# Hyperbolic graph layer, then sparse edge messages with GELU and layer norm

A Trainium2 kernel in Tile, and a series of changes to it. Each change is traced through the code, then its result is given.

After the set-up, a loop runs `layer0` over 22 row blocks: SyncE loads `aT`, TensorE multiplies it with `y`, and `keys` and `extract` find the nonzero columns of the block from its signs. `layer0_end` turns the block results into `x1`, `x1T`, `s_nm`, `gd` and the DRAM `table`, in two chunks of blocks. The message loop gathers `table` rows with GpSimd DMAs, adds the part that the one-hot matrix `R` selects, applies Gelu and sums into a PSUM bank, and `node` and `finish` do the update and both norms. Overflow and consistency checks on the counts choose a dense path in `tc.If`. Tile dependencies, slot release in `stream`, `small`, `edge`, `fin` and the PSUM pool `ps`, and a few `issue_after` blocks order the engines.

## The inputs

The reference program's inputs, by name, type and shape:

~~~text
x: float32 [2708, 128]
adj: float32 [2708, 2708]
L0_gnn_W: float32 [128, 128]
L1_gnn_msg_w: float32 [128, 256]
L1_gnn_msg_b: float32 [128]
L1_gnn_upd_w: float32 [128, 256]
L1_gnn_upd_b: float32 [128]
L1_gnn_ln_w: float32 [128]
L1_gnn_ln_b: float32 [128]
~~~

## The kernel

This version passes the check below.

~~~python
from contextlib import ExitStack
import numpy as np
import concourse.bass as bass
import concourse.tile as tile
from concourse import mybir
from concourse.masks import make_identity
from concourse._compat import with_exitstack
F32 = mybir.dt.float32
U32 = mybir.dt.uint32
BF16 = mybir.dt.bfloat16
I32 = mybir.dt.int32
AF = mybir.ActivationFunctionType
OP = mybir.AluOpType
AX = mybir.AxisListType
P = 128
BALL_EPS = 1e-5
MIN_NORM = 1e-15
DEN_EPS = 1e-10
LN_EPS = 1e-5
MAGIC = 1597463007.0
FAR = 6.103033
BREAKS = (11, 18)
CHUNKS = [(0, 16), (16, 22)]
GROUPS = [(0, 8), (8, 6), (14, 4), (18, 2), (20, 2)]
EARLY = 8
SPLIT = 16
RING = 7
def group_of(b):
    if b == 0:
        return [
            [(0, 1, 8), (1, 2, 8)],
            [(2, 4, 8), (4, 6, 4), (6, 8, 4)],
            [(8, 10, 4), (10, 12, 4), (12, 14, 4), (14, 16, 4)],
            [(16, 19, 4), (19, 22, 4)],
        ]
    s = [4, 2, 2, 1] if b == 1 else [2, 1, 1, 1] if b < 9 else [1] * 4
    return [[(0, 4, s[0]), (4, 8, s[1]), (8, 16, s[2]), (16, 22, s[3])]]
TILES = [6, 6, 5, 3, 8, 7, 5, 5, 4, 4, 4, 4, 4, 3, 3, 4, 3, 3, 3, 3, 3, 3, 3, 2, 1]
LATE = [0, 0, 0, 3, 2, 3, 2, 2, 1, 1, 2, 2, 2, 1, 1, 2, 1, 1, 2, 1, 2, 2, 2, 1, 1]
SPAN = 8192.0
def lists():
    out, t, c = [], 0, 0
    for b in range(22):
        for groups in group_of(b):
            n, late = TILES[len(out)], LATE[len(out)]
            wa = 8 * sum(g[2] for g in groups if g[0] < SPLIT)
            wb = 8 * sum(g[2] for g in groups if g[0] >= SPLIT)
            wa, wb = wa + 8 * (wa > 0), wb + 8 * (wb > 0)
            out.append((b, groups, c, wa, wb, t, n, late))
            t += n
            c += wa + wb
    return out, t, c
@with_exitstack
def hyperbolic_then_message_kernel(
    ctx: ExitStack,
    tc: tile.TileContext,
    adj: bass.AP,
    adj_t: bass.AP,
    x_nm: bass.AP,
    x_t: bass.AP,
    pack: bass.AP,
    table: bass.AP,
    out: bass.AP,
):
    nc = tc.nc
    N, D = adj.shape[0], P
    assert N % 2 == 0
    NB = (N + P - 1) // P
    NP = NB * P
    rows = [min(P, N - b * P) for b in range(NB)]
    full = NB if rows[-1] == P else NB - 1
    LISTS, NT, NC = lists()
    CMAX = max(v[3] + v[4] for v in LISTS)
    NL = len(LISTS)
    TMAX = max(TILES)
    const = ctx.enter_context(tc.tile_pool(name="const", bufs=1))
    big = ctx.enter_context(tc.tile_pool(name="big", bufs=1))
    sc = ctx.enter_context(tc.tile_pool(name="sc", bufs=1))
    ps = ctx.enter_context(tc.tile_pool(name="ps", bufs=2, space=bass.MemoryType.PSUM))
    pk = const.tile([P, pack.shape[1]], F32, name="pk")
    nc.scalar.dma_start(pk, pack)
    w0_sb, wT, rowvec, o = pk[:, :D], pk[:, D : 5 * D].rearrange("p (i d) -> p i d", d=D), {}, 5 * D
    for name in ("ub", "lw", "lb", "mbr"):
        rowvec[name] = pk[:, o : o + D]
        o += D
    mb, dg = pk[:, o : o + 1], pk[:, o + 1 : o + 1 + NB]
    xT = big.tile([P, NP], F32, name="xT")
    x_sb = big.tile([P, NB, D], F32, name="x_sb")
    for q, (to, of) in enumerate(((xT, x_t), (x_sb.rearrange("p b d -> p (b d)"), x_nm))):
        for h in range(2):
            s = slice(h * NP // 2, (h + 1) * NP // 2)
            nc.sync.dma_start(to[:, s], of[:, s])
    ident = const.tile([P, P], F32, name="ident")
    make_identity(nc, ident)
    ones = const.tile([P, P], F32, name="ones")
    nc.gpsimd.memset(ones, 1.0)
    nhalf = const.tile([P, 1], F32, name="nhalf")
    nc.gpsimd.memset(nhalf, -0.5)
    ones_b = const.tile([P, P], BF16, name="ones_b")
    nc.gpsimd.memset(ones_b, 1.0)
    tri = const.tile([P, P], BF16, name="tri")
    nc.gpsimd.affine_select(
        tri, ones_b, pattern=[[1, P]], compare_op=OP.is_gt, fill=0.0, base=0, channel_multiplier=-1
    )
    loose = dict(allow_small_or_imprecise_dtypes=True)
    iota = const.tile([P, TMAX * P], F32, name="iota")
    nc.gpsimd.iota(iota, pattern=[[1, TMAX * P]], base=0, channel_multiplier=0, **loose)
    iotaN = const.tile([P, P], F32, name="iotaN")
    nc.gpsimd.tensor_scalar(iotaN, iota[:, :P], float(N), 1.0, op0=OP.mult, op1=OP.add)
    nc.gpsimd.tensor_scalar_add(iota, iota, 0.5)
    place = const.tile([P, TMAX], F32, name="place")
    nc.gpsimd.iota(place, pattern=[[P, TMAX]], base=1, channel_multiplier=1, **loose)
    nc.gpsimd.tensor_scalar(place, place, SPAN, float(SPLIT * P), op0=OP.mult, op1=OP.add)
    zs = []
    for i in range(2):
        z = const.tile([P, CMAX + 1], F32, name=f"z{i}")
        nc.gpsimd.iota(z[:, 0:1], pattern=[[0, 1]], base=0, channel_multiplier=1, **loose)
        nc.gpsimd.tensor_scalar(z[:, 0:1], z[:, 0:1], float(N), 1.0, op0=OP.mult, op1=OP.add)
        zs.append(z)
    key = const.tile([P, SPLIT], I32, name="key")
    nc.gpsimd.iota(key, pattern=[[-1, SPLIT]], base=127 + 23, channel_multiplier=0)
    nc.vector.tensor_scalar(key, key, 23, None, op0=OP.logical_shift_left)
    kd = const.tile([P, SPLIT, P], BF16, name="kd")
    nc.gpsimd.affine_select(
        kd,
        key.bitcast(F32).unsqueeze(2).to_broadcast([P, SPLIT, P]),
        pattern=[[0, SPLIT], [-1, P]],
        compare_op=OP.is_equal,
        fill=0.0,
        base=0,
        channel_multiplier=1,
    )
    mrow = const.tile([1, 4, P], BF16, name="mrow")
    nc.gpsimd.iota(mrow, pattern=[[0, 4], [-1, P]], base=P, channel_multiplier=0, **loose)
    R = big.tile([P, NT, P], F32, name="R")
    J = const.tile([P, NT], U32, name="J")
    V = const.tile([P, NT], F32, name="V")
    rid = const.tile([P, NT], F32, name="rid")
    top = const.tile([P, NC], F32, name="top")
    limit = const.tile([P, NT], F32, name="limit")
    nc.gpsimd.memset(limit, N - 1.0)
    for _, _, _, wa, wb, t0, n, late in LISTS:
        if n > late:
            nc.gpsimd.memset(limit[:, t0 : t0 + n - late], SPLIT * P - 1.0)
    deg = const.tile([P, NL, 3], F32, name="deg")
    nc.gpsimd.memset(deg, 0.0)
    oe = const.tile([P, NL, 2], F32, name="oe")
    signs = const.tile([P, NB], F32, name="signs")
    poss = const.tile([P, NL], F32, name="poss")
    cap = const.tile([P, NL], F32, name="cap")
    least = const.tile([P, NL], F32, name="least")
    for l, (_, _, _, wa, wb, _, n, late) in enumerate(LISTS):
        nc.gpsimd.memset(cap[:, l : l + 1], float(n * P))
        nc.gpsimd.memset(least[:, l : l + 1], float((n - late) * P if wa and wb else 0))
    of_block = {b: [l for l, v in enumerate(LISTS) if v[0] == b] for b in range(NB)}
    def gather(o, src, at):
        nc.gpsimd.indirect_dma_start(
            out=o, out_offset=None, in_=src, in_offset=bass.IndirectOffsetOnAxis(ap=at, axis=0)
        )
    mx = big.tile([P, NB, D], F32, name="mx")
    y = big.tile([P, NB, D + 2], F32, name="y")
    nom = big.tile([P, NB, D + 2], F32, name="nom")
    def bank(name, bufs=2):
        return ps.tile([P, 512], F32, name=name, bufs=bufs)
    def flat(t):
        return t.rearrange("p b d -> p (b d)")
    def wide(t, n):
        return t.unsqueeze(1).to_broadcast([P, n, D])
    count = [0]
    def cols(n):
        count[0] += 1
        return sc.tile([P, n], F32, name=f"c{count[0]}")
    def rsqrt(v, n, pool=None):
        if pool is None:
            h, t, o = cols(n).bitcast(I32), cols(n), cols(n)
        else:
            h = pool.tile([P, n], I32, name="rh")
            t = pool.tile([P, n], F32, name="rt")
            o = pool.tile([P, n], F32, name="ro")
        nc.vector.tensor_scalar(h, v.bitcast(I32), 1, None, op0=OP.arith_shift_right)
        nc.vector.tensor_scalar(o.bitcast(I32), h, -1.0, MAGIC, op0=OP.mult, op1=OP.add)
        for _ in range(3):
            nc.vector.tensor_mul(t, o, o)
            nc.vector.scalar_tensor_tensor(t, t, -0.5, v, op0=OP.mult, op1=OP.mult)
            nc.vector.scalar_tensor_tensor(o, t, 1.5, o, op0=OP.add, op1=OP.mult)
        return o
    def root(ss, n):
        a, o = cols(n), cols(n)
        nc.vector.tensor_scalar_max(a, ss, MIN_NORM * MIN_NORM)
        q = rsqrt(a, n)
        nc.vector.tensor_mul(o, a, q)
        return o, q
    def artanh(v, n):
        z, zz, p, a, b = (cols(n) for _ in range(5))
        nc.vector.tensor_scalar_min(z, v, 1.0 - BALL_EPS)
        nc.vector.tensor_scalar(a, z, -1.0, 1.0, op0=OP.mult, op1=OP.add)
        nc.vector.reciprocal(a, a)
        nc.vector.scalar_tensor_tensor(b, z, 1.0, a, op0=OP.add, op1=OP.mult)
        nc.scalar.activation(b, b, AF.Ln)
        nc.vector.tensor_mul(zz, z, z)
        nc.vector.tensor_scalar_mul(p, zz, 1.0 / 15)
        for k in (13, 11, 9, 7, 5, 3):
            nc.vector.scalar_tensor_tensor(p, p, 1.0 / k, zz, op0=OP.add, op1=OP.mult)
        nc.vector.scalar_tensor_tensor(p, p, 1.0, z, op0=OP.add, op1=OP.mult)
        nc.vector.scalar_tensor_tensor(p, z, 0.25, p, op0=OP.is_lt, op1=OP.mult)
        nc.vector.scalar_tensor_tensor(a, z, 0.25, b, op0=OP.is_ge, op1=OP.mult)
        nc.vector.scalar_tensor_tensor(p, a, 0.5, p, op0=OP.mult, op1=OP.add)
        return p
    def touch(func, after):
        nc.scalar.activation(cols(1), after[:, 0:1], func)
    stream = ctx.enter_context(tc.tile_pool(name="stream", bufs=2))
    small = ctx.enter_context(tc.tile_pool(name="small", bufs=2))
    edge = ctx.enter_context(tc.tile_pool(name="edge", bufs=2))
    fin = ctx.enter_context(tc.tile_pool(name="fin", bufs=2))
    ss_x, ss_m = cols(NB), cols(NB)
    touch(AF.Ln, ones)
    quads = [(g, min(4, NB - g)) for g in range(0, NB, 4)]
    for g, n in quads:
        mp = bank("kx")
        for k in range(n):
            s = slice((g + k) * P, (g + k + 1) * P)
            nc.tensor.matmul(mp[:, k * P : (k + 1) * P], lhsT=xT[:, s], rhs=w0_sb, start=True, stop=True)
        setup = nc.scalar.copy(flat(mx[:, g : g + n, :]), mp[:, : n * P])
        t = small.tile([P, 4, D], F32, name="work", bufs=3)
        nc.vector.tensor_mul(t[:, :n, :], mx[:, g : g + n, :], mx[:, g : g + n, :])
        nc.vector.tensor_reduce(ss_m[:, g : g + n], t[:, :n, :], axis=AX.X, op=OP.add)
    for b in range(NB):
        t = small.tile([P, D], F32, name="junk")
        setup = nc.scalar.activation(t, x_sb[:, b, :], AF.Square, accum_out=ss_x[:, b : b + 1])
    xn, xq = root(ss_x, NB)
    ax = artanh(xn, NB)
    nc.vector.tensor_mul(ax, ax, xq)
    touch(AF.Tanh, ax)
    mxn, mxq = root(ss_m, NB)
    a, th, u, v, c = (cols(NB) for _ in range(5))
    nc.vector.tensor_mul(a, ax, mxn)
    nc.scalar.activation(u, a, AF.Exp, scale=-2.0)
    nc.scalar.activation(th, a, AF.Tanh)
    nc.vector.tensor_scalar_add(v, u, 1.0)
    nc.vector.reciprocal(v, v)
    nc.vector.tensor_mul(v, v, v)
    nc.vector.scalar_tensor_tensor(v, u, 4.0, v, op0=OP.mult, op1=OP.mult)
    nc.vector.tensor_scalar_max(v, v, BALL_EPS)
    nc.vector.reciprocal(v, v)
    nc.vector.tensor_mul(c, th, mxq)
    nc.vector.scalar_tensor_tensor(c, v, 2.0, c, op0=OP.mult, op1=OP.mult)
    nc.vector.memset(y[:, :, D + 1 : D + 2], 1.0)
    nc.vector.tensor_scalar(y[:, :, D], v, 2.0, -1.0, op0=OP.mult, op1=OP.add)
    for g, n in quads:
        nc.vector.tensor_mul(
            y[:, g : g + n, :D], mx[:, g : g + n, :], c[:, g : g + n].unsqueeze(2).to_broadcast([P, n, D])
        )
    ss, ssp = cols(NB), cols(NB)
    def layer0(b):
        aT = stream.tile([P, NB, P], F32, name="aT")
        nc.sync.dma_start(aT, adj_t[b])
        sgn = stream.tile([P, NB, P], BF16, name="sgn", bufs=1)
        nc.scalar.activation(sgn, aT, AF.Sign, accum_out=signs[:, b : b + 1])
        op = bank("mp")
        for j in range(NB):
            if j in BREAKS:
                yield
            nc.tensor.matmul(
                op[:, : D + 2], lhsT=aT[:, j, :], rhs=y[:, j, :], start=(j == 0), stop=(j == NB - 1)
            )
        nc.vector.scalar_tensor_tensor(
            nom[:, b, :], y[:, b, :], dg[:, b : b + 1], op[:, : D + 2], op0=OP.mult, op1=OP.add
        )
        v, t = nom[:, b, :D], small.tile([P, D], F32, name="junk")
        nc.scalar.activation(t, v, AF.Square, accum_out=ss[:, b : b + 1])
        t = small.tile([P, D], F32, name="junk_p", bufs=1)
        nc.vector.scalar_tensor_tensor(
            t, v, 0.0, v, op0=OP.max, op1=OP.mult, accum_out=ssp[:, b : b + 1]
        )
        yield sgn
    def keys(l, sgn):
        b, groups, c0, wa, wb, *_ = LISTS[l]
        w = len(groups) * P
        kp = bank("kx")
        nc.tensor.matmul(
            kp[:, :w], lhsT=ones_b[0:1, :], rhs=mrow.rearrange("p g m -> p (g m)")[:, :w], start=True, stop=False
        )
        for i, (j0, j1, _) in enumerate(groups):
            for j in range(j0, j1):
                q = j if j0 < SPLIT else j - SPLIT + 10
                nc.tensor.matmul(
                    kp[:, i * P : (i + 1) * P], lhsT=sgn[:, j, :], rhs=kd[:, q, :], start=False,
                    stop=(i == len(groups) - 1 and j == j1 - 1),
                )
        c = c0 + 8 * (wa > 0)
        for i, (_, _, S) in enumerate(groups):
            seg = kp[:, i * P : (i + 1) * P].rearrange("p (m s) -> p s m", s=S)
            for s in range(S):
                nc.vector.max(top[:, c : c + 8], seg[:, s, :])
                c += 8
        t = small.tile([P, 4 * P], BF16, name="junk_s", bufs=1)
        nc.scalar.activation(t[:, :w], kp[:, :w], AF.Sign, accum_out=poss[:, l : l + 1])
    EXP = 0x7F800000
    def extract(l):
        b, groups, c0, wa, wb, t0, n, late = LISTS[l]
        C = wa + wb
        def tmp(name, dt=F32, w=CMAX):
            return small.tile([P, w], dt, name=name)[:, :C]
        tk = top[:, c0 : c0 + C]
        u0, u1 = 8 * (wa > 0), C - 8 * (wb > 0)
        lead, rest = tmp("lead"), tmp("rest")
        nc.vector.tensor_scalar(
            lead.bitcast(I32)[:, u0:u1], tk.bitcast(I32)[:, u0:u1], EXP, None, op0=OP.bitwise_and
        )
        nc.vector.tensor_tensor(rest[:, u0:u1], tk[:, u0:u1], lead[:, u0:u1], op=OP.subtract)
        if wa:
            nc.vector.max(tk[:, 0:8], rest[:, 8:wa])
        if wb:
            nc.vector.max(tk[:, C - 8 : C], rest[:, wa : C - 8])
        m = tmp("m")
        parts = [(k, s) for k, s in ((0, slice(0, wa)), (1, slice(wa, C))) if s.stop > s.start]
        for k, s in parts:
            nc.vector.tensor_scalar(
                m[:, s], tk[:, s], 256.0, None, op0=OP.is_ge, op1=OP.add, accum_out=deg[:, l, k + 1 : k + 2]
            )
        whole = tmp("whole", I32)
        nc.scalar.copy(whole, tk)
        op = bank("sel", 1)
        db = small.tile([P, 3], BF16, name="db")
        nc.scalar.copy(db, deg[:, l, :])
        nc.tensor.matmul(op[:, 0:2], lhsT=tri, rhs=db[:, 1:3], start=True, stop=False)
        nc.tensor.matmul(op[:, 0:2], lhsT=ones_b, rhs=db[:, 0:2], start=False, stop=True)
        nc.scalar.copy(oe[:, l, :], op[:, 0:2])
        mid = small.tile([P, 2], F32, name="mid")
        nc.vector.scalar_tensor_tensor(mid, op[:, 0:2], -2.0, deg[:, l, 1:3], op0=OP.mult, op1=OP.subtract)
        for k, _ in parts:
            first = n - late if k and wa else 0
            dl = deg[:, l, k + 1 : k + 2]
            for k0 in range(first, n, 4):
                k1 = min(n, k0 + 4)
                r0 = small.tile([P, 4 * P], F32, name="work", bufs=3)[:, : (k1 - k0) * P]
                nc.scalar.activation(r0, iota[:, k0 * P : k1 * P], AF.Abs, scale=2.0, bias=mid[:, k : k + 1])
                o = flat(R[:, t0 + k0 : t0 + k1, :])
                if k and wa:
                    nc.vector.scalar_tensor_tensor(o, r0, dl, o, op0=OP.is_lt, op1=OP.add)
                else:
                    nc.vector.tensor_scalar(o, r0, dl, None, op0=OP.is_lt)
        yield
        scan, code = tmp("scan"), tmp("code")
        bits, low = tmp("bits", I32), tmp("low", I32)
        nc.vector.tensor_scalar(
            bits, tk.bitcast(I32), 16, 0x7F80, op0=OP.logical_shift_right, op1=OP.bitwise_and
        )
        nc.vector.tensor_scalar(low, whole, 255, None, op0=OP.bitwise_and)
        for k, s in parts:
            nc.vector.tensor_tensor_scan(scan[:, s], m[:, s], m[:, s], oe[:, l, k : k + 1], op0=OP.add, op1=OP.max)
            nc.vector.scalar_tensor_tensor(
                code[:, s], bits[:, s], 17281.0 + 768 * k, low[:, s], op0=OP.subtract, op1=OP.add
            )
        z = zs[l % 2][:, : C + 1]
        nc.vector.scalar_tensor_tensor(z[:, 1:], scan, SPAN, code, op0=OP.mult, op1=OP.add)
        F = small.tile([P, TMAX], U32, name="F", bufs=3)
        step = 512 // (C + 1)
        for k0 in range(0, n, step):
            k1 = min(n, k0 + step)
            w = k1 - k0
            t = slice(t0 + k0, t0 + k1)
            sp = bank("sel", 1)[:, : w * (C + 1)].rearrange("p (t c) -> p t c", t=w)
            for k in range(w):
                nc.tensor.matmul(sp[:, k, :], lhsT=R[:, t0 + k0 + k, :], rhs=z, start=True, stop=True)
            dist = small.tile([P, 512], F32, name="work", bufs=3)[:, : w * C].rearrange("p (t c) -> p t c", t=w)
            nc.vector.tensor_tensor(
                dist, sp[:, :, 1:], place[:, k0:k1].unsqueeze(2).to_broadcast([P, w, C]), op=OP.subtract
            )
            nc.scalar.copy(rid[:, t], sp[:, :, 0])
            near = small.tile([P, TMAX], F32, name="near")[:, :w]
            nc.vector.tensor_reduce(near, dist, axis=AX.X, op=OP.min, apply_absolute_value=True)
            nc.vector.scalar_tensor_tensor(J[:, t], near, -1.0, limit[:, t], op0=OP.add, op1=OP.min)
            nc.vector.scalar_tensor_tensor(
                F[:, k0:k1], J[:, t], float(b * P * N - 1), rid[:, t], op0=OP.add, op1=OP.add
            )
        for t in range(t0, t0 + n):
            gather(V[:, t : t + 1], adj.rearrange("i (j o) -> (i j) o", o=1), F[:, t - t0 : t - t0 + 1])
    x1, x1T = x_sb, xT
    s_nm = mx
    def layer0_end(b0, b1):
        n = b1 - b0
        sb = slice(b0, b1)
        den, r = nom[:, sb, D], nom[:, sb, D + 1]
        di, t, v, e, f = (cols(n) for _ in range(5))
        nc.vector.tensor_scalar_max(di, den, DEN_EPS)
        nc.vector.tensor_scalar_min(t, den, -DEN_EPS)
        nc.vector.scalar_tensor_tensor(di, den, 0.0, di, op0=OP.is_ge, op1=OP.mult)
        nc.vector.scalar_tensor_tensor(t, den, 0.0, t, op0=OP.is_lt, op1=OP.mult)
        nc.vector.tensor_add(di, di, t)
        nc.vector.reciprocal(di, di)
        nc.vector.tensor_mul(v, di, di)
        nc.vector.tensor_mul(v, v, ss[:, sb])
        tn, tq = root(v, n)
        a = artanh(tn, n)
        touch(AF.Gelu, a)
        nc.vector.scalar_tensor_tensor(e, a, 0.5, r, op0=OP.mult, op1=OP.mult)
        nc.vector.tensor_scalar(e, e, FAR, -FAR, op0=OP.min, op1=OP.max)
        nc.vector.tensor_mul(e, e, tq)
        nc.vector.tensor_mul(e, e, di)
        w, p = cols(n), cols(n)
        nc.vector.tensor_sub(w, ss[:, sb], ssp[:, sb])
        nc.vector.scalar_tensor_tensor(p, e, 0.0, ssp[:, sb], op0=OP.is_ge, op1=OP.mult)
        nc.vector.tensor_scalar(t, e, 0.0, None, op0=OP.is_lt)
        nc.vector.scalar_tensor_tensor(w, w, 0.0, t, op0=OP.max, op1=OP.mult)
        nc.vector.tensor_add(w, w, p)
        nc.vector.tensor_mul(t, e, e)
        nc.vector.tensor_mul(w, w, t)
        un, uq = root(w, n)
        nc.scalar.activation(f, un, AF.Tanh)
        nc.vector.tensor_mul(f, f, uq)
        nc.vector.tensor_mul(f, f, e)
        if b1 < NB:
            touch(AF.Ln, un)
        yield
        st, mv = sc.tile([P, n, 6], F32, name=f"st{b0}"), sc.tile([P, n, 2], F32, name=f"mv{b0}")
        parts = [(g, min(4, b1 - g)) for g in range(b0, b1, 4)]
        for g, gn in parts:
            tm = nom[:, g : g + gn, :D]
            for k in range(gn):
                nc.scalar.activation(nom[:, g + k, :D], nom[:, g + k, :D], AF.Relu, scale=f[:, g + k - b0 : g + k - b0 + 1])
            nc.vector.tensor_add(tm, tm, x_sb[:, g : g + gn, :])
            for k in range(gn):
                nc.vector.bn_stats(st[:, g + k - b0, :], nom[:, g + k, :D])
                nc.vector.bn_aggr(mv[:, g + k - b0, :], st[:, g + k - b0, :])
        ve = cols(n)
        nc.vector.tensor_scalar_add(ve, mv[:, :, 1], LN_EPS)
        rs = rsqrt(ve, n)
        yield
        for g, gn in parts:
            tp = bank("kx")
            for k in range(gn):
                i = g + k - b0
                nc.vector.tensor_scalar(
                    x1[:, g + k, :], nom[:, g + k, :D], mv[:, i, 0:1], rs[:, i : i + 1], op0=OP.subtract, op1=OP.mult
                )
                nc.tensor.transpose(tp[:, k * P : (k + 1) * P], x1[:, g + k, :], ident)
            nc.scalar.copy(x1T[:, g * P : (g + gn) * P], tp[:, : gn * P])
            dt = edge.tile([P, 4, D], F32, name="dt", bufs=1)
            for k0 in range(0, gn, 2):
                n2 = min(2, gn - k0)
                sd = bank("X")
                for k in range(n2):
                    i = slice((g + k0 + k) * P, (g + k0 + k + 1) * P)
                    nc.tensor.matmul(
                        sd[:, 2 * k * D : 2 * (k + 1) * D], lhsT=x1T[:, i], rhs=flat(wT[:, 0:2, :]), start=True, stop=True
                    )
                sd = sd.rearrange("p (b h d) -> p h b d", h=2, d=D)[:, :, :n2, :]
                last["ACT"] = nc.scalar.copy(dt[:, k0 : k0 + n2, :], sd[:, 1])
                i = slice(g + k0, g + k0 + n2)
                nc.vector.tensor_add(s_nm[:, i, :], sd[:, 0], wide(rowvec["mbr"], n2))
            nc.sync.dma_start(
                table[g * P : (g + gn) * P, :].rearrange("(b p) d -> p b d", p=P), dt[:, :gn, :]
            )
            last["DVE"] = nc.vector.tensor_add(nom[:, g : g + gn, :D], s_nm[:, g : g + gn, :], dt[:, :gn, :])
    last = {}
    ends, found, placed = [], [], []
    with tc.issue_after(setup.ins):
        for b in range(NB):
            work = layer0(b)
            next(work)
            for x in placed:
                next(x, None)
            placed = []
            next(work)
            for x in found:
                next(x)
            placed, found = found, []
            sgn = next(work)
            for l in of_block[b]:
                keys(l, sgn)
                found.append(extract(l))
            if b == 0 or b == NB - 1:
                for x in found:
                    next(x)
                    next(x, None)
                for x in placed:
                    next(x, None)
                found, placed = [], []
            for e in ends:
                next(e, None)
            for b0, b1 in CHUNKS:
                if b == b1 - 1 and b1 < NB:
                    ends.append(layer0_end(b0, b1))
                    next(ends[-1])
    for e in ends:
        for _ in e:
            pass
    with tc.high_priority():
        for _ in layer0_end(*CHUNKS[-1]):
            pass
    gd = nom
    for ins in last.values():
        ctx.enter_context(tc.issue_after(ins.ins))
    for g, n in quads:
        nc.scalar.activation(gd[:, g : g + n, :D], gd[:, g : g + n, :D], AF.Gelu)
        for k in range(n):
            nc.scalar.mul(gd[:, g + k, :D], gd[:, g + k, :D], dg[:, g + k : g + k + 1])
    xlb = y
    for g, n in quads:
        nc.vector.tensor_add(xlb[:, g : g + n, :D], x1[:, g : g + n, :], wide(rowvec["lb"], n))
    def moments(v, st, mv, ks, k0=0):
        for k in ks:
            nc.vector.bn_stats(st[:, k - k0, :], v[:, k, :])
            nc.vector.bn_aggr(mv[:, k, :], st[:, k - k0, :])
    def inverse_root(ve, n, pool, last):
        if not last:
            return rsqrt(ve, n, pool)
        o = pool.tile([P, n], F32, name="ro")
        nc.gpsimd.tensor_tensor(o, ve, nhalf[:, 0:1].to_broadcast([P, n]), op=OP.pow)
        return o
    def update(h, k, b, ags):
        up = bank("sel", 1)
        s = slice(b * P, (b + 1) * P)
        nc.tensor.matmul(up[:, :D], lhsT=x1T[:, s], rhs=wT[:, 2, :], start=True, stop=False)
        for ag in ags:
            nc.tensor.matmul(up[:, :D], lhsT=ag, rhs=wT[:, 3, :], start=False, stop=False)
        nc.tensor.matmul(up[:, :D], lhsT=ones[0:1, :], rhs=rowvec["ub"][0:1, :], start=False, stop=True)
        nc.scalar.activation(h[:, k, :], up[:, :D], AF.Gelu)
    def finish(h, b0, n, pool, last):
        mv = mvs.pop(b0)
        ve = pool.tile([P, n], F32, name="ve1")
        nc.vector.tensor_scalar_add(ve, mv[:, :, 1], LN_EPS)
        rs = inverse_root(ve, n, pool, last)
        yield
        st = pool.tile([P, n, 6], F32, name="st1")
        mw = pool.tile([P, n, 2], F32, name="mv1")
        for k in range(n):
            v = h[:, k, :]
            nc.vector.scalar_tensor_tensor(v, v, mv[:, k, 0:1], rowvec["lw"], op0=OP.subtract, op1=OP.mult)
            nc.vector.scalar_tensor_tensor(v, v, rs[:, k : k + 1], xlb[:, b0 + k, :D], op0=OP.mult, op1=OP.add)
            moments(h, st, mw, [k])
            if k % 2 and k + 1 < n:
                yield
        ve = pool.tile([P, n], F32, name="ve1")
        nc.vector.tensor_scalar_add(ve, mw[:, :, 1], LN_EPS)
        yield
        rs = inverse_root(ve, n, pool, last)
        if not last:
            nb = pool.tile([P, n], F32, name="nb")
            nc.vector.scalar_tensor_tensor(nb, mw[:, :, 0], -1.0, rs, op0=OP.mult, op1=OP.mult)
        for k in range(n):
            v, r = h[:, k, :], rows[b0 + k]
            if last:
                nc.vector.tensor_scalar(v, v, mw[:, k, 0:1], rs[:, k : k + 1], op0=OP.subtract, op1=OP.mult)
            else:
                nc.scalar.activation(v, v, AF.Identity, scale=rs[:, k : k + 1], bias=nb[:, k : k + 1])
            nc.sync.dma_start(out[(b0 + k) * P : (b0 + k) * P + r, :], h[:r, k, :])
        yield
    mvs = {}
    def first(h, b0, n, pool, k):
        if k == 0:
            mvs[b0] = pool.tile([P, n, 2], F32, name="mv0")
        st = pool.tile([P, 1, 6], F32, name="st0")
        nc.vector.tensor_add(h[:, k, :], h[:, k, :], x1[:, b0 + k, :])
        moments(h, st, mvs[b0], [k], k)
    def node(h, k, b, b0, n, ag, more, pool):
        agT = edge.tile([P, P], F32, name="agT")
        nc.scalar.copy(agT, ag[:, :P])
        yield
        update(h, k, b, [agT, *more])
        yield
        first(h, b0, n, pool, k)
        if k == n - 1:
            yield
            yield from finish(h, b0, n, pool, last=(b == NB - 1))
    queue = []
    def step():
        for g in list(queue):
            if next(g, queue) is queue:
                queue.remove(g)
    def ring(w):
        return edge.tile([P, 4, P], F32, name="dd", bufs=RING)[:, :w, :]
    def messages(b, ag, tiles, first, final, bins, room=ring):
        for q, k0 in enumerate(range(0, len(tiles), 4)):
            ts = tiles[k0 : k0 + 4]
            w = len(ts)
            dd = room(w)
            X = bank(bins[q % len(bins)]).rearrange("p (t d) -> p t d", d=D)[:, :w, :]
            rv = edge.tile([P, 4, P], F32, name="rv", bufs=3)
            for k, t in enumerate(ts):
                gather(dd[:, k, :], table[: SPLIT * P] if t in soon else table, J[:, t : t + 1])
                nc.tensor.matmul(X[:, k, :], lhsT=R[:, t, :], rhs=s_nm[:, b, :], start=True, stop=True)
                nc.vector.tensor_scalar(
                    rv[:, k, :], iotaN, rid[:, t : t + 1], V[:, t : t + 1], op0=OP.is_equal, op1=OP.mult
                )
            nc.vector.tensor_tensor(dd, X, dd, op=OP.add)
            nc.scalar.activation(dd, dd, AF.Gelu)
            for k in range(w):
                nc.tensor.matmul(
                    ag[:, :P],
                    lhsT=dd[:, k, :],
                    rhs=rv[:, k, :],
                    start=(first and k0 == 0 and k == 0),
                    stop=(final and k0 + k == len(tiles) - 1),
                )
            step()
    def own(b, ag):
        nc.tensor.matmul(ag[:, :P], lhsT=gd[:, b, :D], rhs=ident, start=True, stop=False)
    early, late, soon = {}, {}, set()
    for b in range(NB):
        spans = [(t0, t0 + n - lt, t0 + n) for l in of_block[b] for *_, t0, n, lt in [LISTS[l]]]
        early[b] = [t for a, e, _ in spans for t in range(a, e)]
        late[b] = [t for _, e, z in spans for t in range(e, z)]
        soon.update(early[b])
    slab, quads_in = stream.tile([P, NB, P], F32, name="aT"), [0, 0]
    def roomy(w):
        quads_in[0] += 1
        if quads_in[0] <= RING:
            return ring(w)
        quads_in[1] += w
        return slab[:, quads_in[1] - w : quads_in[1], :]
    for b in range(EARLY):
        ag = bank("ag", 1)
        own(b, ag)
        messages(b, ag, early[b], False, True, ["X"], roomy)
        nc.scalar.copy(gd[:, b, :D], ag[:, :P])
    for g0, gn in GROUPS:
        h = gd[:, g0 : g0 + gn, :D]
        for b in range(g0, g0 + gn):
            ag = bank("mp")
            if b < EARLY:
                messages(b, ag, late[b], True, True, ["X", "kx"])
            else:
                own(b, ag)
                messages(b, ag, early[b] + late[b], False, True, ["X", "kx"])
            queue.append(node(h, b - g0, b, g0, gn, ag, [gd[:, b, :D]] if b < EARLY else [], fin))
    while queue:
        step()
    bad = sc.tile([P, NL], F32, name="bad")
    nc.vector.tensor_add(bad, oe[:, :, 1], deg[:, :, 2])
    nc.vector.tensor_tensor(bad, bad, cap, op=OP.is_gt)
    low_ = sc.tile([P, NL], F32, name="low_")
    nc.vector.tensor_tensor(low_, oe[:, :, 1], least, op=OP.is_lt)
    nc.vector.tensor_add(bad, bad, low_)
    runs = []
    for _, _, c0, wa, wb, *_ in LISTS:
        if runs and runs[-1][2:4] == (wa, wb):
            runs[-1] = (*runs[-1][:4], runs[-1][4] + 1)
        else:
            runs.append((c0, 0, wa, wb, 1))
    seconds = [
        top[:, c0 : c0 + k * (wa + wb)].rearrange("p (k w) -> p k w", w=wa + wb)[:, :, s]
        for c0, _, wa, wb, k in runs
        for s in ([slice(0, 8)] if wa else []) + ([slice(wa + wb - 8, wa + wb)] if wb else [])
    ]
    bad1 = sc.tile([P, len(seconds) + 2], F32, name="bad1")
    for i, v in enumerate(seconds):
        k = v.shape[1]
        f = small.tile([P, NL, 8], F32, name="bits3")[:, :k, :]
        nc.vector.tensor_scalar(f.bitcast(I32), v.bitcast(I32), EXP, None, op0=OP.bitwise_and)
        nc.vector.tensor_tensor(f, v, f, op=OP.subtract)
        nc.vector.tensor_reduce(bad1[:, i : i + 1], f, axis=AX.XY, op=OP.max)
    nc.vector.tensor_reduce(
        bad1[:, -2:-1], top.rearrange("p (k e) -> p k e", e=8)[:, :, 7], axis=AX.X, op=OP.max
    )
    nc.vector.tensor_scalar(bad1[:, :-1], bad1[:, :-1], 256.0, None, op0=OP.is_ge)
    nc.vector.tensor_reduce(bad1[:, -1:], bad, axis=AX.X, op=OP.max)
    flags = sc.tile([P, 2], F32, name="flags")
    nc.vector.tensor_reduce(flags[:, 0:1], bad1, axis=AX.X, op=OP.max)
    nc.vector.tensor_reduce(flags[:, 1:2], poss, axis=AX.X, op=OP.add)
    nc.vector.tensor_scalar(
        flags[:, 1:2], flags[:, 1:2], float(P * sum(len(v[1]) for v in LISTS)), None, op0=OP.not_equal
    )
    cnt = sc.tile([P, 2], F32, name="cnt")
    nc.vector.tensor_reduce(cnt[:, 0:1], signs, axis=AX.X, op=OP.add)
    nc.vector.tensor_reduce(cnt[:, 1:2], deg.rearrange("p l k -> p (l k)"), axis=AX.X, op=OP.add)
    bp = bank("sel", 1)
    nc.tensor.matmul(bp[:, 0:2], lhsT=ones, rhs=flags, start=True, stop=True)
    nc.tensor.matmul(bp[:, 2:4], lhsT=ones, rhs=cnt, start=True, stop=True)
    tot = sc.tile([P, 4], F32, name="tot")
    nc.scalar.copy(tot, bp[:, 0:4])
    nc.vector.tensor_tensor(tot[:, 2:3], tot[:, 2:3], tot[:, 3:4], op=OP.not_equal)
    nc.vector.tensor_add(tot[:, 0:1], tot[:, 0:1], tot[:, 1:2])
    nc.vector.tensor_add(tot[:, 0:1], tot[:, 0:1], tot[:, 2:3])
    flag = sc.tile([P, 1], I32, name="flag")
    nc.vector.tensor_copy(flag, tot[:, 0:1])
    dense = nc.values_load(flag[0:1, 0:1], min_val=0, max_val=2 * P + 1)
    with tc.If(dense > 0):
        with tc.tile_pool(name="dn", bufs=1) as dn:
            room = R.rearrange("p t i -> p (t i)")
            dT, sT, agT, row = (room[:, k * NP : (k + 1) * NP] for k in range(4))
            ge = flat(mx)
            nc.vector.memset(agT, 0.0)
            for c0 in range(0, NP, 512):
                c1_ = min(NP, c0 + 512)
                dp = bank("mp")
                nc.tensor.matmul(dp[:, : c1_ - c0], lhsT=wT[:, 1, :], rhs=x1T[:, c0:c1_], start=True, stop=True)
                nc.vector.tensor_copy(dT[:, c0:c1_], dp[:, : c1_ - c0])
                sp = bank("kx")
                nc.tensor.matmul(sp[:, : c1_ - c0], lhsT=wT[:, 0, :], rhs=x1T[:, c0:c1_], start=True, stop=True)
                nc.vector.tensor_scalar_add(sT[:, c0:c1_], sp[:, : c1_ - c0], mb)
            with tc.For_i(0, N, 1) as i:
                nc.sync.dma_start(row[:, :N], adj[bass.ds(i, 1), :].to_broadcast([P, N]))
                nc.scalar.activation(ge[:, :N], dT[:, :N], AF.Gelu, bias=sT[:, bass.ds(i, 1)])
                nc.vector.tensor_mul(ge[:, :N], ge[:, :N], row[:, :N])
                nc.vector.tensor_reduce(agT[:, bass.ds(i, 1)], ge[:, :N], axis=AX.X, op=OP.add)
            for b in range(NB):
                h = dn.tile([P, 1, D], F32, name="h")
                update(h, 0, b, [agT[:, b * P : (b + 1) * P]])
                first(h, b, 1, dn, 0)
                for _ in finish(h, b, 1, dn, last=False):
                    pass
_INS = [
    "x",
    "adj",
    "L0_gnn_W",
    "L1_gnn_msg_w",
    "L1_gnn_msg_b",
    "L1_gnn_upd_w",
    "L1_gnn_upd_b",
    "L1_gnn_ln_w",
    "L1_gnn_ln_b",
]
def by_partition(a, w):
    n = a.shape[0]
    nb = (n + P - 1) // P
    whole = np.zeros((nb * P, w), a.dtype)
    whole[:n] = a.reshape(n, w)
    return whole.reshape(nb, P, w).transpose(1, 0, 2).reshape(P, nb * w)
def layouts(x, adj, w0, msg_w, msg_b, upd_w, upd_b, ln_w, ln_b):
    n = adj.shape[0]
    nb = (n + P - 1) // P
    whole = np.zeros((nb * P, nb * P), adj.dtype)
    whole[:n, :n] = adj
    np.fill_diagonal(whole, 0.0)
    t = whole.reshape(nb, P, nb, P).transpose(0, 3, 2, 1)
    xt = np.zeros((P, nb * P), x.dtype)
    xt[:, :n] = x.T
    parts = [w0] + [w[:, h * P : (h + 1) * P].T for w in (msg_w, upd_w) for h in (0, 1)]
    parts += [np.broadcast_to(v, (P, P)) for v in (upd_b, ln_w, ln_b, msg_b)]
    parts += [msg_b.reshape(P, 1), by_partition(np.diagonal(adj), 1)]
    return {
        "adj_t": np.ascontiguousarray(t),
        "x_nm": by_partition(x, P),
        "x_t": xt,
        "pack": np.ascontiguousarray(np.concatenate(parts, axis=1)),
    }
def kernel(**inputs):
    import numpy as _np
    import concourse.bacc as _bacc
    import concourse.tile as _tile
    from concourse import mybir as _mybir
    from concourse.bass_utils import run_bass_kernel_spmd as _run
    nc = _bacc.Bacc("TRN2", target_bir_lowering=False, num_devices=1)
    arrays = {}
    def put(name, a):
        a = _np.ascontiguousarray(a)
        arrays[f"in_{name}_dram"] = a
        return nc.dram_tensor(f"in_{name}_dram", a.shape, _mybir.dt.from_np(a.dtype), kind="ExternalInput").ap()
    arrays_in = [_np.asarray(inputs[name]) for name in _INS]
    adj = put("adj", arrays_in[1])
    args = {name: put(name, a) for name, a in layouts(*arrays_in).items()}
    shape = arrays_in[0].shape
    table = nc.dram_tensor("table_dram", (-(-shape[0] // P) * P, P), F32, kind="Internal").ap()
    out = nc.dram_tensor("out_0_dram", shape, _mybir.dt.from_np(_np.dtype("float32")), kind="ExternalOutput").ap()
    with _tile.TileContext(nc) as tc:
        hyperbolic_then_message_kernel(
            tc,
            adj,
            *args.values(),
            table,
            out,
        )
    r = _run(nc, [arrays], core_ids=[0])
    return r.results[0]["out_0_dram"]
~~~

## The check

Each version is built for the chip and then run in the instruction-level simulator with its race detector on. The run must end, and the outputs must be finite and agree with the reference within bounds. A version can fail by a data race (a PSUM bank conflict among them), a semaphore race, a deadlock, NaN or inf, wrong values, a read of memory that it has not written, or a refusal by the build. The simulator fills memory that was never written with NaN and refuses most reads of bytes that still belong to an earlier tile. Tile gives a tile its slot at its first write; tiles of one tag take their slots in the order in which the code first writes them, while other ready work may be reordered; a deadlock over slots is found when the kernel is built.

## Change 1, to the kernel above

~~~diff
--- before.py
+++ after.py
@@ -376,11 +376,13 @@
             )
         for t in range(t0, t0 + n):
             gather(V[:, t : t + 1], adj.rearrange("i (j o) -> (i j) o", o=1), F[:, t - t0 : t - t0 + 1])
-    x1, x1T = x_sb, xT
+    x1, x1T, gd = x_sb, xT, nom
     s_nm = mx
     def layer0_end(b0, b1):
         n = b1 - b0
         sb = slice(b0, b1)
+        count[0] = 0
+        touch(AF.Ln, ones)
         den, r = nom[:, sb, D], nom[:, sb, D + 1]
         di, t, v, e, f = (cols(n) for _ in range(5))
         nc.vector.tensor_scalar_max(di, den, DEN_EPS)
~~~

The change resets `count[0]` at the start of each `layer0_end`, so `cols` names repeat in `sc`, adds `touch(AF.Ln, ones)` there, and binds `gd` to `nom` earlier. Two things are to be checked: whether every reused `c` name belongs to a tile whose last access comes before the new tile's first write in code order, and whether the resulting slot waits form no cycle with `layer0`, `keys` and `layer0_end`.

Counted through the set-up, `cols` hands out `c1` to `c26`, and the last two are `ss, ssp = cols(NB), cols(NB)`. `c1` to `c24` have their last access before the loop over blocks. After the reset, `root(w, n)` in `layer0_end(0, 16)` ends at `c24`, so `touch(AF.Ln, un)` asks for `c25` and `ve` for `c26`. `sc` has one buffer per tag, while `layer0` still writes `ss` and `ssp` for blocks 16 to 21 and `layer0_end(16, 22)` reads them. These two names are still live.

The waits close into a circle. `ve` waits for the slot of `ssp`. `rs` comes from `ve`, and the transposes into `tp = bank("kx")`, traced at block 17, need `rs`. `keys` of block 18 takes its `kx` bank behind them, so the single `sgn` buffer of block 18 is not released. Blocks 19 and 20 hold both `aT` buffers while their Sign activations wait for `sgn`. Block 21 cannot load, its `ssp` column is not written, and `ssp` keeps its slot.

Verdict: it deadlocks.

Result: the version deadlocked.

~~~text
DeadlockException: Deadlock detected!
Tile c25_2684 (needed by I-2685, InstActivation from kernel.py::210) is waiting for a slot of tag 'c25' (without tag= or offset=, a tile's tag is its name) of pool 'sc' (bufs=1); all of that tag's slots are held by c25_396.
Tile sgn_3207 (needed by I-3208, InstActivation from kernel.py::258) is waiting for a slot of tag 'sgn' (without tag= or offset=, a tile's tag is its name) of pool 'stream' (bufs=1); all of that tag's slots are held by sgn_3088.
Tile aT_3443 (needed by I-3444, InstDMACopy from kernel.py::256) is waiting for a slot of tag 'aT' (without tag= or offset=, a tile's tag is its name) of pool 'stream' (bufs=2); all of that tag's slots are held by aT_3205, aT_3324.
[cut]
~~~

## Change 2, to the kernel above

~~~diff
--- before.py
+++ after.py
@@ -251,12 +251,13 @@
             y[:, g : g + n, :D], mx[:, g : g + n, :], c[:, g : g + n].unsqueeze(2).to_broadcast([P, n, D])
         )
     ss, ssp = cols(NB), cols(NB)
+    products = []
     def layer0(b):
         aT = stream.tile([P, NB, P], F32, name="aT")
         nc.sync.dma_start(aT, adj_t[b])
         sgn = stream.tile([P, NB, P], BF16, name="sgn", bufs=1)
         nc.scalar.activation(sgn, aT, AF.Sign, accum_out=signs[:, b : b + 1])
-        op = bank("mp")
+        op = bank("mp", 3)
         for j in range(NB):
             if j in BREAKS:
                 yield
~~~

The change requests three buffers instead of two for the `mp` accumulator tile in `layer0` and adds an unused list `products`. Two things are to be checked: whether the banks of `kx`, `mp`, `X`, `sel` and `ag` together fit the eight PSUM banks, and whether the `mp` tiles requested with three buffers and those requested later with two can share one tag.

A `bank` tile is `[P, 512]` in F32, which is 2 KiB per partition and so one PSUM bank. `kx`, `mp` and `X` take the default of two buffers, and `sel` and `ag` are requested with 1, which makes 2 + 2 + 2 + 1 + 1 = 8. With three buffers for `mp` the sum is 9, one bank more than there is.

The tag of a tile is its name, so `op = bank("mp", 3)` in `layer0` and `ag = bank("mp")` in the loop over `GROUPS` share the tag `mp` of pool `ps`. All tiles of a tag share one set of slots, which has one count. The 22 `layer0` blocks are traced first and set it to three. The `EARLY` loop uses `bank("ag", 1)`, so `ag = bank("mp")` is the first request that says two.

This contradiction is met before the bank total. It is visible in that one `tile()` call, while the total needs every request, and `dp = bank("mp")` of the dense path is still to be traced. The build stops at `ag = bank("mp")`.

Verdict: the build refuses it.

Result: the version was refused by the build.

~~~text
AssertionError: In a pool, same tags must have the same bufs, align_bytes and offset, but bufs 2 != 3 or align_bytes 32 != 32 or offset None != None for mp
  line 759, in kernel: hyperbolic_then_message_kernel(
  line 622, in hyperbolic_then_message_kernel: ag = bank("mp")
  line 164, in bank: return ps.tile([P, 512], F32, name=name, bufs=bufs)
~~~

## Change 3, to the kernel above

~~~diff
--- before.py
+++ after.py
@@ -410,8 +410,6 @@
         nc.scalar.activation(f, un, AF.Tanh)
         nc.vector.tensor_mul(f, f, uq)
         nc.vector.tensor_mul(f, f, e)
-        if b1 < NB:
-            touch(AF.Ln, un)
         yield
         st, mv = sc.tile([P, n, 6], F32, name=f"st{b0}"), sc.tile([P, n, 2], F32, name=f"mv{b0}")
         parts = [(g, min(4, b1 - g)) for g in range(b0, b1, 4)]
@@ -446,7 +444,7 @@
                         sd[:, 2 * k * D : 2 * (k + 1) * D], lhsT=x1T[:, i], rhs=flat(wT[:, 0:2, :]), start=True, stop=True
                     )
                 sd = sd.rearrange("p (b h d) -> p h b d", h=2, d=D)[:, :, :n2, :]
-                last["ACT"] = nc.scalar.copy(dt[:, k0 : k0 + n2, :], sd[:, 1])
+                nc.scalar.copy(dt[:, k0 : k0 + n2, :], sd[:, 1])
                 i = slice(g + k0, g + k0 + n2)
                 nc.vector.tensor_add(s_nm[:, i, :], sd[:, 0], wide(rowvec["mbr"], n2))
             nc.sync.dma_start(
~~~

The change removes the `touch(AF.Ln, un)` in `layer0_end` and stops recording the copy into `dt` as `last["ACT"]`, leaving only the `DVE` entry. Two things are to be checked: whether data dependencies and slot order alone place the later ScalarE work on `gd` and the message tiles correctly, and whether each `AF.Ln` in the last `layer0_end` still runs with its table loaded.

`nc.scalar.copy(dt[:, k0 : k0 + n2, :], sd[:, 1])` still runs; only the issue edge that held later ScalarE instructions behind it is gone. The Gelu on `gd[:, g : g + n, :D]` reads what `nc.vector.tensor_add(nom[:, g : g + gn, :D], s_nm[:, g : g + gn, :], dt[:, :gn, :])` wrote, over the same blocks, and that add reads `dt`. Copy, add and Gelu are thus ordered by data. A message Gelu reads `dd` after VectorE's `nc.vector.tensor_tensor(dd, X, dd, op=OP.add)`, which is still traced behind `last["DVE"]`. The message `X` banks are first written after the `sd` banks of that tag, and an `sd` bank is released by its copy and its add. Neither needs later ScalarE work, so the slots form no circle.

`touch` writes a one-column tile of its own and only calls the function early. The Trainium skill's ScalarE page says that a back-end pass puts a load before every activation that needs one, so `nc.scalar.activation(b, b, AF.Ln)` in the last `artanh` has its table. The price is time alone.

Verdict: it passes the check.

Result: the version passed the check.
